# A change to a kernel

A Trainium2 kernel in raw Bass for eight cores. Each change is traced through the code before it is run; then its result is given, and at the end why.

## The inputs

From the reference program:

~~~python
kernel_name = 'mk_prb_d1_jaxref_1024_49d7ec'
~~~

The reference program's inputs, by name, type and shape, before any split over the cores:

~~~text
L0_attn_x: float32 [8, 2048, 1024]
L0_attn_norm_w: float32 [1024]
L0_attn_v_w: float32 [1024, 1024]
L0_attn_v_b: float32 [1024]
L0_attn_mx_w: float32 [3200, 1024]
L0_attn_mx_b: float32 [3200]
L0_attn_h_w: float32 [1024, 1024]
L0_attn_h_b: float32 [1024]
L0_attn_gamma: float32 [2, 128]
L0_attn_beta: float32 [2, 128]
L0_attn_alpha_rb: float32 [1, 128]
L0_attn_beta_rb: float32 [1, 128]
L0_attn_xproj_w: float32 [96, 1024]
L0_attn_dt_w: float32 [1024, 64]
L0_attn_dt_b: float32 [1024]
L0_attn_A_log: float32 [1024, 16]
L0_attn_D_p: float32 [1024]
L0_ffn_gate_w: float32 [1024, 64]
L0_ffn_shared_gate_w: float32 [1024, 1]
L0_ffn_shared_gate_up_w: float32 [1024, 4096]
L0_ffn_shared_down_w: float32 [2048, 1024]
L0_ffn_expert_gate_up_w: float32 [64, 1024, 1024]
L0_ffn_expert_down_w: float32 [64, 512, 1024]
~~~

## The kernel

This version passes the check below. Parts that the changes do not touch are left out, as marked.

~~~python
import numpy as np
import ml_dtypes
import concourse.bass as bass
import concourse.mybir as mybir
from concourse.bass import IndirectOffsetOnAxis
from concourse.bass_utils import run_bass_kernel_spmd
from contextlib import ExitStack
F32 = mybir.dt.float32
BF16 = mybir.dt.bfloat16
U32 = mybir.dt.uint32
AF = mybir.ActivationFunctionType
OP = mybir.AluOpType
AX = mybir.AxisListType
NCORES = 8
B, L, D = 8, 2048, 1024
# ... lines 16 to 18 left out
E = 64
CAP = 512
# ... lines 21 to 25 left out
NO = L // 128
DROP = 65536.0
def _host_arrays(inputs):
# ... lines 29 to 47 left out
    be = np.asarray(inputs["L0_attn_beta_rb"], f32).reshape(ZDIM)
# ... lines 49 to 54 left out
    a["sel"] = np.tile(np.eye(32, dtype=f32), (3, 1)).astype(ml_dtypes.bfloat16)
# ... lines 56 to 67 left out
    a["identity"] = np.eye(128, dtype=f32)
    a["identity_bf"] = np.eye(128, dtype=ml_dtypes.bfloat16)
    a["ones_f"] = np.ones((128, 128), f32)
# ... lines 71 to 77 stand in the diff
    ang = np.arange(L, dtype=np.float64)[:, None] * freqs[None, :]
    a["cos2"] = asc(np.concatenate([np.cos(ang).T, np.cos(ang).T], 0).astype(f32))
    a["sin2"] = asc(np.concatenate([-np.sin(ang).T, np.sin(ang).T], 0).astype(f32))
    return a
class Region:
    def __init__(self, tensor, start, words):
        self.t, self.off, self.end = tensor, start, start + words
    def raw(self, words):
        a = self.t[:, self.off:self.off + words]
        self.off += (words + 15) & ~15
        assert self.off <= self.end, (self.off, self.end)
        return a
    def f32(self, *shape):
        a = self.raw(int(np.prod(shape)))
        return a.rearrange("p (a c) -> p a c", a=shape[0]) if len(shape) == 2 else a
    def u32(self, *shape):
        return self.raw(int(np.prod(shape))).bitcast(U32)
    def bf(self, *shape):
        n = int(np.prod(shape))
        a = self.raw((n + 1) // 2).bitcast(BF16)[:, :n]
        return a.rearrange("p (a c) -> p a c", a=shape[0]) if len(shape) == 2 else a
def build_program():
# ... lines 100 to 103 left out
    def S(name):
        if name not in sem_table:
            sem_table[name] = spare.pop(0) if spare else stk.enter_context(nc.semaphore(name))
        return sem_table[name]
    din = {}
    def dram_in(name, shape, dt=F32):
        din[name] = nc.dram_tensor(name, list(shape), dt, kind="ExternalInput").ap()
        return din[name]
    x_own = dram_in("x_own", (L, D))
    for i in range(NCORES):
        dram_in(f"xr{i}", (1024, 2048))
    for nm, shp in [
# ... lines 116 to 121 left out
        ("gate_w", (128, 8 * E)), ("sg_w", (128, 8)), ("sgu_w", (16 * 128, 8 * 256)), ("sdown_w", (ISH, D)),
# ... lines 123 to 135 stand in the diff
    xn_own_d = dram_t("xn_own_d", (L, D), BF16)
    xn2T_d = dram_t("xn2T_d", (D, L))
    base_d = dram_t("base_d", (L, D))
    rT_d = dram_t("rT_d", (D, L))
    mxT_d = dram_t("mxT_d", (D, L), BF16)
    v_d = dram_t("v_d", (L, D), BF16)
    gtab_d = dram_t("gtab_d", (E * CAP, 1), U32)
    out_all = dram_t("out_all", (E * CAP, D), BF16)
    L_d = dram_t("L_d", (D, L))
    psum = stk.enter_context(nc.psum_tensor("psum", [128, 4096], F32))
    pb = [psum[:, i * 512:(i + 1) * 512] for i in range(8)]
    AR = 50688
    ar = stk.enter_context(nc.sbuf_tensor("ar", [128, AR], F32))
    def small(name, shape, dt=F32):
        return stk.enter_context(nc.sbuf_tensor(name, list(shape), dt))
    consts = []
# ... lines 152 to 155 left out
    c_ident = const("identity", (128, 128))
# ... lines 157 to 176 left out
    norm_w = const("norm_w", (128, 8))
# ... lines 178 to 180 left out
    s_rstd = s_rs[:, 0:NO]
    s_s2 = s_rs[:, NO:2 * NO]
    s_rp1 = s_rs[:, 2 * NO:3 * NO]
    s_nmr = small("s_nmr", (128, NO))
    s_qg = small("s_qg", (128, 1))
    s_qb = small("s_qb", (128, 1))
    s_gx = small("s_gx", (128, NO * 8), U32)
# ... lines 188 to 191 left out
    A = Region(ar, 0, AR - 1024)
    s_onesf = A.f32(128)
    s_onesb = c_onesb[:, :]
    s_tri = A.bf(128)
    s_before = A.bf(7, 128)
    s_gate = A.f32(8, E)
    s_gwc = A.bf(8, E)
    s_sgw = A.bf(8)
# ... lines 200 to 203 left out
    s_xnT = A.bf(8, L)
    at_x2T = A.off
    s_x2T = A.bf(8, L)
    at_xc = A.off
    s_xc = [A.f32(8, 512) for _ in range(2)]
    at_x2c = A.off
    s_x2c = A.f32(8, 512)
    at_vw = A.off
    s_vw = A.bf(8, D)
# ... lines 213 to 225 stand in the diff
    s_dg = [A.f32(128) for _ in range(6)]
    s_m8 = A.f32(8, 8)
    s_m8o = A.f32(NO, 8)
    s_ixo = A.u32(NO * 8)
# ... lines 230 to 232 left out
    s_masko = A.bf(NO, E)
    s_bse = A.f32(E)
    s_e512 = A.f32(E)
    s_pf = s_rep
    s_V = Region(ar, at_xnb, NO * E).f32(NO, E)
# ... lines 238 to 240 left out
    s_e8 = Region(ar, at_dg + 512, NO * 8).f32(NO, 8)
    s_ws = A.f32(NO)
    s_sg = A.f32(NO)
# ... lines 244 to 249 stand in the diff
    s_sdw = o.bf(16, D)
    o = Region(ar, at_x2c, 4096)
    s_wgu = [o.bf(8, 256) for _ in range(4)]
# ... lines 253 to 275 stand in the diff
    turn = {}
    for what, i in SEQ:
        if what in ("XP", "V", "UP", "DN"):
# ... lines 279 to 285 left out
    with nc.Block() as block:
# ... lines 287 to 289 left out
        def store_ln(s, i):
# ... lines 291 to 313 stand in the diff
            s.dma_start(out=s_before, in_=din["before"].rearrange("p (b c) -> p b c", b=7)).then_inc(S("const_in"), 16)
# ... lines 315 to 332 stand in the diff
                    if i >= 2:
                        s.wait_ge(S("pair_free"), turn["DN", i - 2] + 1)
                    s.dma_start(out=s_xb[i % 2], in_=x_own[i * 128:(i + 1) * 128, :]).then_inc(S(f"xb_in{i % 2}"), 16)
                    if i >= 1:
                        store_dn(s, i - 1)
            store_dn(s, NO - 1)
# ... lines 339 to 344 stand in the diff
        def _(g):
            g.dma_start(out=s_xt[0], in_=din["xr0"][0:128, :].rearrange("p (c t) -> p c t", c=8)).then_inc(S("xt_in0"), 16)
            g.dma_start(out=w_xp, in_=din["xproj_wT"].rearrange("(hc p) f -> p hc f", p=128)).then_inc(S("w_in"), 16)
# ... lines 348 to 357 stand in the diff
                if what == "R":
                    while loaded < min(64, 4 * i + 8):
                        if loaded >= 4:
                            g.wait_ge(S("r_pe"), loaded - 3)
                        b, q = divmod(loaded, 8)
# ... lines 363 to 374 stand in the diff
                elif what == "UP":
                    hf, f, sd = i
                    if hf == 0 and f == 0 and sd == 0:
                        g.wait_ge(S("v_pe"), NO)
                        g.wait_ge(S("xp_pe"), NXP)
                        g.dma_start(out=s_sdw, in_=din["sdown_w"].rearrange("(c p) d -> p c d", p=128)).then_inc(S("sdw_in"), 16)
                    u = 16 * hf + f + 3
                    if sd == 1 and 4 <= u < 32:
# ... lines 383 to 397 stand in the diff
            for h in range(8):
                mm = t.matmul(pb[6][:, 0:E], s_onesf, s_gate[:, h, :], start=(h == 0), stop=(h == 7))
            mm.then_inc(S("gm_pe"), 1)
# ... lines 401 to 425 stand in the diff
                        count_pe(t, i - 1)
                elif what == "XP":
                    n = turn[what, i]
# ... lines 429 to 436 stand in the diff
                    for h in range(8):
# ... lines 438 to 447 stand in the diff
                    t.wait_ge(S("xp_act"), i + 1)
                    for q in range(4):
                        n = turn[what, (i, q)]
                        free_pair(t, n)
                        for m in range(2):
                            mm = t.matmul(PAIR[n % 2][m][:, :], w_dt[0:64, 2 * q + m, :], s_dtin[0:64, i * 512:(i + 1) * 512],
                                          start=True, stop=True)
                        mm.then_inc(S("dt_pe"), 1)
# ... lines 456 to 467 left out
                elif what == "UP":
# ... lines 469 to 475 left out
                    for m in range(2):
                        for h in range(8):
                            mm = t.matmul(PAIR[n % 2][m][:, :], s_wgu[u % 4][:, h, m * 128:(m + 1) * 128], s_xnT[:, h, cols],
                                          start=(h == 0), stop=(h == 7))
                    mm.then_inc(S("up_pe"), 1)
                elif what == "DN":
# ... lines 482 to 486 left out
                    for d in range(2):
                        for f in range(16):
                            mm = t.matmul(PAIR[n % 2][d][:, :], s_act[:, f, (i % 8) * 128:(i % 8 + 1) * 128],
                                          s_sdw[:, f, d * 512:(d + 1) * 512], start=(f == 0), stop=(f == 15))
# ... lines 491 to 509 stand in the diff
                if what == "ST":
                    a.wait_ge(S("rr_dve"), i + 1)
                    c4 = slice(4 * i, 4 * i + 4)
                    a.activation(s_rs[:, 0:2 * NO].rearrange("p (a c) -> p a c", a=2)[:, :, c4], s_rr[:, :, c4], AF.Sqrt).then_inc(S("sq_act"), 1)
# ... lines 514 to 536 stand in the diff
                    a.wait_ge(S("xp_pe"), i + 1)
# ... lines 538 to 544 stand in the diff
                    for q in range(4):
# ... lines 546 to 549 left out
                        for m in range(2):
                            g8 = 2 * q + m
                            op = a.activation(s_xc[i % 2][:, g8, :], PAIR[n % 2][m][:, :], AF.Sigmoid, scale=-1.0,
                                              bias=s_ndtb[:, g8:g8 + 1])
# ... lines 554 to 571 left out
                elif what == "UP":
# ... lines 573 to 578 stand in the diff
                elif what == "DN":
                    a.wait_ge(S(f"xb_in{i % 2}"), 16 * (i // 2 + 1))
                    a.activation(s_xb[i % 2], s_xb[i % 2], AF.Identity, bias=s_nmr[:, i:i + 1],
                                 scale=s_rp1[:, i:i + 1]).then_inc(S("xb_act"), 1)
                elif what == "FW":
                    a.wait_ge(S("nb_dve"), 1)
                    for k in range(NO):
                        op = a.activation(s_e8[:, k, :], s_m8o[:, k, :], AF.Exp, bias=s_nb[:, k:k + 1],
                                          scale=s_rstd[:, k:k + 1], accum_out=s_ws[:, k:k + 1])
# ... lines 588 to 592 left out
        def _(v):
            chain = S("dve_chain")
            n = 0
            v.wait_ge(S("const_in"), 16 * NC)
            v.tensor_scalar(s_ndtb[:, :], dt_b[:, :], -1.0, None, OP.mult).then_inc(S("ndtb"), 1)
            v.tensor_scalar(s_qg[:, :], g0[:, :], sc128, None, OP.mult)
            v.tensor_scalar(s_qb[:, :], b0[:, :], sc128, None, OP.mult)
            v.tensor_scalar(s_e512, c_iota64[:, :], 512.0, None, OP.mult)
            v.wait_ge(S("gm_pe"), 1)
            v.scalar_tensor_tensor(s_gwc, pb[6][:, 0:E].unsqueeze(1).broadcast_to([128, 8, E]), -1.0 / D, s_gate,
                                   OP.mult, OP.add).then_inc(S("gwc"), 1)
# ... lines 604 to 612 stand in the diff
                        n += 1
                    v.wait_ge(chain, n)
                    c4 = slice(4 * i, 4 * i + 4)
                    mean = s_mv[:, c4, 0]
                    var = s_mv[:, c4, 1]
                    v.tensor_scalar(s_tmp[:, c4], var, EPS, None, OP.add).then_inc(chain, 1)
# ... lines 619 to 626 left out
                    v.tensor_scalar(s_tmp[:, c4], s_tmp[:, c4], EPS, None, OP.add).then_inc(chain, 1)
# ... lines 628 to 631 left out
                    v.tensor_scalar(s_rp1[:, c4], s_rstd[:, c4], 1.0, None, OP.add).then_inc(chain, 1)
# ... lines 633 to 656 stand in the diff
                    for j in range(8):
                        v.max(m8[:, j, :], pl[:, j * E:(j + 1) * E]).then_inc(chain, 1)
                    n += 8
                    v.wait_ge(chain, n)
                    for j in range(8):
                        v.match_replace(s_rep[:, j * E:(j + 1) * E], m8[:, j, :], pl[:, j * E:(j + 1) * E], -3e38).then_inc(chain, 1)
# ... lines 663 to 703 left out
                elif what == "DN":
# ... lines 705 to 707 left out
                    if i == 0:
                        v.wait_ge(S("sg_act"), 1)
                    if i >= 2:
                        v.wait_ge(S(f"bo_out{i % 2}"), 16 * (i // 2))
                    for d in range(2):
                        cols = slice(d * 512, (d + 1) * 512)
                        op = v.scalar_tensor_tensor(s_bo[i % 2][:, cols], PAIR[nn % 2][d][:, :], s_sg[:, i:i + 1],
# ... lines 715 to 744 stand in the diff
                        q = 8 * i + j
                        if j >= 2:
                            v.wait_ge(chain, n - 1)
                        v.scalar_tensor_tensor(s_sc[j % 2], c_iota64[:, :], s_ixf[:, q:q + 1], s_V[:, i, :],
                                               OP.is_equal, OP.mult, accum_out=s_slot[:, q:q + 1]).then_inc(chain, 1)
                        n += 1
                    v.wait_ge(chain, n)
                    v.tensor_copy(s_gx[:, 8 * i:8 * i + 8], s_slot[:, 8 * i:8 * i + 8]).then_inc(S("gx"), 1)
                elif what == "FW":
# ... lines 754 to 761 left out
                    v.scalar_tensor_tensor(s_w8[:, :], s_slot, DROP, s_e8.rearrange("p k j -> p (k j)"),
                                           OP.is_lt, OP.mult).then_inc(chain, 1)
                    n += 1
    A = Region(ar, 0, AR - 1024)
# ... lines 766 to 769 left out
    s_xB = A.f32(1024)
# ... lines 771 to 778 stand in the diff
    s_eact = [A.bf(4, 512) for _ in range(2)]
# ... lines 780 to 785 stand in the diff
    PB, PC = psum[:, 0:1024], psum[:, 1024:2048]
    PG, PU, PT, PO = pb[4], pb[5], pb[6], pb[7]
    def scan_step(r):
        ph, q = divmod(r, 64)
        nn, g = divmod(q, 4)
        gh, c2 = divmod(ph, 2)
        return ph, c2, nn, g, (4 * gh + g) * NST + nn
    with nc.Block() as block:
        def load_uL(s, ph):
            gh, c2 = divmod(ph, 2)
            cols = slice(c2 * 1024, (c2 + 1) * 1024)
# ... lines 797 to 904 left out
        def _(s):
            for sem in of_first:
                s.sem_clear(sem)
            for half in range(2):
                if half:
                    s.wait_ge(S("gt_pe"), half)
                s.dma_start(out=s_gtraw, in_=gtab_d[half * 16384:(half + 1) * 16384, :].rearrange(
                    "(g i) x -> g (i x)", g=128)).then_inc(S("gt_in"), 16)
# ... lines 913 to 918 stand in the diff
            for q in range(2):
# ... lines 920 to 924 left out
            gather(g, last, 0)
            for ex in range(E):
                if ex + 1 < E:
                    gather(g, last, ex + 1)
# ... lines 929 to 934 stand in the diff
                t.wait_ge(S("gt_in"), 16 * (half + 1))
                if half:
                    t.wait_ge(S("gt_sb"), half)
                t.transpose(PT[:, 0:128], s_gtraw.bitcast(F32), c_ident[:, :]).then_inc(S("gt_pe"), 1)
# ... lines 939 to 1000 left out
        def _(v):
# ... lines 1002 to 1004 left out
            for r in range(NU):
# ... lines 1006 to 1032 left out
                v.tensor_tensor(s_hy, s_hh, PC, OP.mult).then_inc(S("scan_hy"), 1)
# ... lines 1034 to 1036 left out
                    v.wait_ge(S("scan_cry"), 64 * (ph // 2 + 1))
# ... lines 1038 to 1064 stand in the diff
    s_xh = [A.f32(512) for _ in range(2)]
# ... lines 1066 to 1069 left out
    s_snm = A.f32(NO)
# ... lines 1071 to 1089 stand in the diff
    PU, PH, PC, PT = pb[4], pb[5], pb[6], pb[7]
# ... lines 1091 to 1095 left out
    for G in range(5):
# ... lines 1097 to 1105 left out
    with nc.Block() as block:
        def load_g(s, G):
            s.dma_start(out=s_mxT[0], in_=mxT_d.rearrange("(g p) t -> p g t", p=128)[
                :, :, G * 512:(G + 1) * 512]).then_inc(S("mxg_in"), 16)
        def store(s, q):
            i, d = divmod(q, 2)
            s.wait_ge(S("fin"), q + 1)
            s.dma_start(out=y_out[i * 128:(i + 1) * 128, d * 512:(d + 1) * 512], in_=s_o[q % 2]).then_inc(S(f"y_out{q % 2}"), 16)
# ... lines 1114 to 1121 stand in the diff
            s.dma_start(out=s_bs[1][0:1, :], in_=din["hb_row"][:, 512:1024]).then_inc(S("brow_in"), 16)
            for cc in range(4):
                if cc:
                    s.wait_ge(S("rot"), 4 * cc)
                s.dma_start(out=s_csn, in_=din["cos2"][:, cc * 512:(cc + 1) * 512]).then_inc(S("cs_in"), 16)
                s.dma_start(out=s_sn2, in_=din["sin2"][:, cc * 512:(cc + 1) * 512]).then_inc(S("cs_in"), 16)
# ... lines 1128 to 1134 left out
            for what, i in ORDER:
# ... lines 1136 to 1147 left out
                elif what == "UH":
                    if i == 0:
                        s.wait_ge(S("b3_in"), 48)
                    for d in range(2):
# ... lines 1152 to 1154 left out
                        cols = slice(d * 512, (d + 1) * 512)
# ... lines 1156 to 1164 left out
                s.wait_ge(S(f"y_out{p}"), 16 * 16)
# ... lines 1166 to 1173 stand in the diff
            last = g.to_reg(E * CAP - 1)
            g.wait_ge(S("p1_pe"), NP1)
            for q in range(3):
                g.memset(s_crow[q], 0.0).then_inc(S("crow_zero"), 1)
# ... lines 1178 to 1426 left out
        before = np.zeros((128, 7, 128), ml_dtypes.bfloat16)
# ... lines 1428 to 1434 left out
~~~

## The check

Each version is built for the chip and then run in the instruction-level simulator with its race detector on. The run must end, and the outputs must be finite and agree with the reference within bounds. A version can fail by a data race, a semaphore race, a deadlock, NaN or inf, wrong values, a read of memory that it has not written, or a refusal by the build. The simulator fills memory that was never written with NaN and refuses most reads of bytes that still belong to an earlier tile.

## Change 1, to the kernel above

~~~diff
--- before.py
+++ after.py
@@ -71,7 +71,8 @@
     a["ones_bf"] = np.ones((128, 128), ml_dtypes.bfloat16)
     a["tri_excl_bf"] = np.triu(np.ones((128, 128), f32), 1).astype(ml_dtypes.bfloat16)
     a["diagmask_bf"] = np.triu(np.full((128, 128), -1e30, f32), 1).astype(ml_dtypes.bfloat16)
-    a["tokid"] = (np.arange(NO)[None, :] * 128 + np.arange(128)[:, None]).astype(np.uint32)
+    a["iota_bf"] = np.broadcast_to(np.arange(32, dtype=f32), (128, 32)).astype(ml_dtypes.bfloat16)
+    a["row1"] = np.arange(1, 129, dtype=f32).reshape(128, 1)
     a["iota64_row"] = np.broadcast_to(np.arange(64, dtype=f32), (128, 64)).copy()
     half = ZDIM // 2
     freqs = np.exp(np.arange(half, dtype=np.float64) * (-np.log(10000.0) / half))
@@ -123,13 +124,12 @@
         ("egu_w", (E, D, 2 * IEXP)), ("edown_w", (E, IEXP, D)),
         ("identity", (128, 128)), ("ones_f", (128, 128)),
         ("iota64_row", (128, 64)), ("mxb_row", (1, MXF)), ("hb_row", (1, D)),
-        ("cos2", (128, L)), ("sin2", (128, L)), ("cpool", (128, 8)),
+        ("cos2", (128, L)), ("sin2", (128, L)), ("cpool", (128, 8)), ("row1", (128, 1)),
     ]:
         dram_in(nm, shp)
     for nm, shp in [("tri_excl_bf", (128, 128)), ("ones_bf", (128, 128)), ("identity_bf", (128, 128)), ("diagmask_bf", (128, 128)),
-                    ("before", (128, 7 * 128)), ("sel", (96, 32))]:
+                    ("before", (128, 7 * 128)), ("iota_bf", (128, 32)), ("sel", (96, 32))]:
         dram_in(nm, shp, BF16)
-    dram_in("tokid", (128, NO), U32)
     y_out = nc.dram_tensor("y", [L, D], F32, kind="ExternalOutput").ap()
     def dram_t(name, shape, dt=F32):
         return nc.dram_tensor(name, list(shape), dt).ap()
@@ -213,13 +213,14 @@
     s_xt = [A.bf(8, 256) for _ in range(4)]
     at_xn = A.off
     s_xn = [A.f32(D) for _ in range(3)]
-    s_xn += [Region(ar, at_vw + q * D, D).f32(D) for q in range(4)]
+    s_xn += [Region(ar, at_xc + q * D, D).f32(D) for q in range(8)]
+    NX = len(s_xn)
     at_xnb = A.off
     s_xnb = [A.bf(D) for _ in range(2)]
     s_bn = [A.f32(2, 6) for _ in range(2)]
     s_mv = A.f32(NO, 2)
-    s_tok = A.u32(NO)
-    s_none = A.u32(E * CAP // 128)
+    s_row1 = A.f32(1)
+    s_iotab = A.bf(32)
     s_rr = A.f32(2, NO)
     s_tmp = A.f32(NO)
     at_dg = A.off
@@ -244,6 +245,15 @@
     s_bcs = [A.f32(512) for _ in range(2)]
     s_vo = [a.bitcast(BF16) for a in s_bcs]
     s_s1 = [Region(ar, at_dg, 512).f32(512), s_gate.rearrange("p h e -> p (h e)")]
+    o = Region(ar, at_xn, 3072)
+    s_oh = []
+    for _ in range(2):
+        s_oh.append((o.bf(32, 16), o.bf(32, 32), o.bf(32, 32), o.bf(32, 16)))
+    s_tab = Region(ar, at_xn + 256, 1024).f32(1024)
+    o = Region(ar, at_xn, 2048)
+    s_rnd, s_hif = [o.f32(NO, E) for _ in range(2)]
+    s_hi = Region(ar, at_dg, 512).bf(NO, E)
+    s_lo = s_gate.rearrange("p h e -> p (h e)").bitcast(BF16).rearrange("p (k e) -> p k e", k=NO)
     o = Region(ar, at_xc, 8192)
     s_act = o.bf(16, 1024)
     o = Region(ar, at_x2T, 8192)
@@ -253,23 +263,23 @@
     o = Region(ar, at_vw, 4096)
     s_xb = [o.f32(D) for _ in range(2)]
     s_bo = [o.f32(D) for _ in range(2)]
-    late = [(s_onesf, "ones_f"), (s_tri, "tri_excl_bf"), (s_tok, "tokid")]
+    late = [(s_onesf, "ones_f"), (s_tri, "tri_excl_bf"), (s_row1, "row1"), (s_iotab, "iota_bf")]
     NC = len(consts) + len(late) + 2
     SEQ = []
     SEQ += [("ST", 0), ("ST", 1), ("LN", 0), ("R", 0), ("ST", 2), ("LN", 1), ("R", 1), ("ST", 3), ("LN", 2), ("LN", 3)]
-    SEQ += [("XP", tc) for tc in range(4)] + [("G", 0)]
+    SEQ += [("P", 0)] + [("XP", tc) for tc in range(4)] + [("G", 0)]
     main = []
     for tc in range(4):
         main += [("DT", tc)] + [("V", 4 * tc + i) for i in range(4)]
     for hf in range(2):
         main += [("UP", (hf, f, s)) for f in range(16) for s in range(2)]
         main += [("DN", 8 * hf + k) for k in range(8)]
-    side = [("R", g) for g in range(2, 16)] + [("FB", 0)] + [("F", k) for k in range(NO)] + [("FW", 0)]
-    due = [3 * (g + 1) for g in range(14)] + [44] + [46 + k for k in range(NO)] + [64]
+    side = [(3 * (g + 1), ("R", g + 2)) for g in range(14)] + [(44, ("FB", 0))] + [(46 + k, ("F", k)) for k in range(NO)]
+    side += [(1 + n // 2, ("T", divmod(n, NO))) for n in range(2 * NO)] + [(64, ("FW", 0))]
+    side.sort(key=lambda d: d[0])
     for i, m in enumerate(main):
-        while side and due[0] <= i:
-            SEQ.append(side.pop(0))
-            due.pop(0)
+        while side and side[0][0] <= i:
+            SEQ.append(side.pop(0)[1])
         SEQ.append(m)
     assert not side
     PAIR = [(pb[1], pb[2]), (pb[3], pb[4])]
@@ -291,23 +301,23 @@
             cols = slice(i * 512, (i + 1) * 512)
             s.wait_ge(S("x2_dve"), 8 * (i + 1))
             s.dma_start(out=xn2T_d.rearrange("(h p) t -> p h t", p=128)[:, :, cols], in_=s_x2c).then_inc(S("x2_out"), 16)
-            if i < 2:
-                s.wait_ge(S("xnT_act"), i + 1)
-                for h in range(2):
-                    s.dma_start(out=s_xc[i][:, :, h * 256:(h + 1) * 256],
-                                in_=din["xr0"][(2 * (i + 2) + h) * 128:(2 * (i + 2) + h + 1) * 128, :].rearrange(
-                                    "p (c t) -> p c t", c=8)).then_inc(S(f"xc_in{i}"), 16)
+        def load_x(s, i):
+            for k in range(4 * i, 4 * i + 4):
+                if k >= NX:
+                    s.wait_ge(S("ln_pe"), 8 * ((k - NX) // 4 + 1))
+                s.dma_start(out=s_xn[k % NX], in_=x_own[k * 128:(k + 1) * 128, :]).then_inc(S(f"x_in{k % 2}"), 16)
         def store_dn(s, k):
             s.wait_ge(S("pair_free"), turn["DN", k] + 1)
             s.dma_start(out=base_d[k * 128:(k + 1) * 128, :], in_=s_bo[k % 2]).then_inc(S(f"bo_out{k % 2}"), 16)
         def count_pe(t, i):
             t.wait_ge(S("r_mask"), i + 1)
             if i == 2:
-                t.wait_ge(S("x2_dve"), 32)
+                t.wait_ge(S("sg_act"), 1)
             t.matmul(pb[0][:, :], s_before[:, i // 2 - 1, :], s_mask[i % 2], start=(i == 2), stop=(i == 15)).then_inc(S("cnt_pe"), 1)
         @block.sync
         def _(s):
-            for tt, src in consts:
+            load_x(s, 0)
+            for tt, src in consts[0::2]:
                 s.dma_start(out=tt[:, :], in_=src).then_inc(S("const_in"), 16)
             for tt, nm in late:
                 s.dma_start(out=tt, in_=din[nm]).then_inc(S("const_in"), 16)
@@ -315,18 +325,17 @@
             s.dma_start(out=s_gate, in_=din["gate_w"].rearrange("p (h e) -> p h e", h=8)).then_inc(S("const_in"), 16)
             for what, i in SEQ:
                 if what == "ST":
-                    for k in range(4 * i, 4 * i + 4):
-                        if k >= 7:
-                            s.wait_ge(S("xn_act"), k - 6)
-                        s.dma_start(out=s_xn[k % 7], in_=x_own[k * 128:(k + 1) * 128, :]).then_inc(S(f"x_in{k % 7}"), 16)
-                    if i == 0:
-                        for q in range(2):
-                            for h in range(2):
-                                s.dma_start(out=s_xc[q][:, :, h * 256:(h + 1) * 256],
-                                            in_=din["xr0"][(2 * q + h) * 128:(2 * q + h + 1) * 128, :].rearrange(
-                                                "p (c t) -> p c t", c=8)).then_inc(S(f"xc_in{q}"), 16)
+                    if i:
+                        load_x(s, i)
                 elif what == "LN":
                     store_ln(s, i)
+                elif what == "T" and i[1] == NO - 1:
+                    h = i[0]
+                    s.wait_ge(S("tab_dve"), h + 1)
+                    for e in range(8):
+                        s.dma_start(out=gtab_d.rearrange("(g e p i) x -> e p g (i x)", g=8, e=8, p=16)[e][:, 4 * h:4 * h + 4, :],
+                                    in_=s_tab.bitcast(U32).rearrange("p (g c) -> p g c", g=4)[
+                                        e * 16:(e + 1) * 16, :, e * 32:(e + 1) * 32]).then_inc(S("tab_out"), 16)
                 elif what == "DN":
                     if i == 0:
                         s.wait_ge(S("v_pe"), NO)
@@ -339,6 +348,7 @@
             for p in range(2):
                 s.wait_ge(S(f"bo_out{p}"), 16 * 8)
             s.wait_ge(S("x2_out"), 16 * 4)
+            s.wait_ge(S("tab_out"), 16 * 16)
             for p in range(2):
                 s.wait_ge(S(f"xno_out{p}"), 16 * 8)
         @block.gpsimd
@@ -348,10 +358,6 @@
             g.dma_start(out=w_dt[0:64], in_=din["dt_wT"].rearrange("r (c f) -> r c f", c=8)).then_inc(S("w_in"), 16)
             g.dma_start(out=s_sgw, in_=din["sg_w"]).then_inc(S("w_in"), 16)
             g.dma_start(out=w_vb[0:1], in_=din["v_b"]).then_inc(S("w_in"), 16)
-            last = g.to_reg(E * CAP - 1)
-            g.memset(s_none, L).then_inc(S("none_set"), 1)
-            g.wait_ge(S("none_set"), 1)
-            g.dma_start(out=gtab_d.rearrange("(p i) x -> p (i x)", p=128), in_=s_none).then_inc(S("none_out"), 16)
             g.wait_ge(S("const_in"), 16 * NC)
             loaded = 1
             for n, (what, i) in enumerate(SEQ):
@@ -363,12 +369,14 @@
                         g.dma_start(out=s_xt[loaded % 4], in_=din[f"xr{b}"][q * 128:(q + 1) * 128, :].rearrange(
                             "p (c t) -> p c t", c=8)).then_inc(S(f"xt_in{loaded % 4}"), 16)
                         loaded += 1
-                elif what == "LN" and i == 3:
-                    g.wait_ge(S("xn_act"), NO)
-                    g.dma_start(out=s_vw, in_=din["v_wT"].rearrange("(c p) d -> p c d", p=128)).then_inc(S("vw_in"), 16)
+                elif what == "LN":
+                    g.wait_ge(S("x2_dve"), 8 * (i + 1))
+                    g.tensor_copy(s_x2T[:, :, i * 512:(i + 1) * 512], s_x2c).then_inc(S("x2T_set"), 1)
+                    if i == 0:
+                        g.dma_start(out=s_vw, in_=din["v_wT"].rearrange("(c p) d -> p c d", p=128)).then_inc(S("vw_in"), 16)
                 elif what == "DT" and i == 0:
                     g.wait_ge(S("x2_out"), 16 * 4)
-                    g.wait_ge(S("x2_act"), 4)
+                    g.wait_ge(S("x2T_set"), 4)
                     for u in range(4):
                         g.dma_start(out=s_wgu[u], in_=din["sgu_w"][u * 128:(u + 1) * 128, :].rearrange(
                             "p (c f) -> p c f", c=8)).then_inc(S(f"wgu_in{u}"), 16)
@@ -383,15 +391,6 @@
                         g.wait_ge(S("up_pe"), 2 * (u - 3))
                         g.dma_start(out=s_wgu[u % 4], in_=din["sgu_w"][(u % 16) * 128:(u % 16 + 1) * 128, :].rearrange(
                             "p (c f) -> p c f", c=8)).then_inc(S(f"wgu_in{u % 4}"), 16)
-                elif what == "F":
-                    g.wait_ge(S("gx"), i + 1)
-                    if i == 0:
-                        g.wait_ge(S("none_out"), 16)
-                    for j in range(8):
-                        g.indirect_dma_start(gtab_d, IndirectOffsetOnAxis(s_gx[:, 8 * i + j:8 * i + j + 1], 0),
-                                             s_tok[:, i:i + 1], None, bounds_check=last,
-                                             oob_is_err=False).then_inc(S("gtab_out"), 16)
-            g.wait_ge(S("gtab_out"), 128 * NO)
         @block.tensor
         def _(t):
             t.wait_ge(S("const_in"), 16 * NC)
@@ -401,25 +400,36 @@
             for what, i in SEQ:
                 if what == "ST":
                     if i >= 2:
-                        t.wait_ge(S("x2_dve"), 8 * (i - 1))
-                    for k in range(4):
-                        for m in range(3):
-                            n = 12 * i + 3 * k + m
-                            t.wait_ge(S("dg_act"), n + 1)
-                            t.matmul(pb[3 * (i % 2) + m][:, k * 128:(k + 1) * 128], s_onesf, s_dg[n % 6],
-                                     start=True, stop=True).then_inc(S("bc_pe"), 1)
+                        t.wait_ge(S("s2_act"), i - 1)
+                    for k in range(4 * i, 4 * i + 4):
+                        t.wait_ge(S("dg_act"), k + 1)
+                        t.matmul(pb[5 * (i % 2)][:, (k % 4) * 128:(k % 4 + 1) * 128], s_onesf, s_dg[k % 6],
+                                 start=True, stop=True).then_inc(S("bc_pe"), 1)
+                elif what == "LN":
+                    t.wait_ge(S("xn_act"), 4 * (i + 1))
+                    for h in range(8):
+                        n = 8 * i + h
+                        if n >= 4:
+                            t.wait_ge(S("xnT_act"), n - 3)
+                            t.wait_ge(S("x2_dve"), n - 3)
+                        for k in range(4):
+                            mm = t.transpose(pb[1 + n % 4][:, k * 128:(k + 1) * 128],
+                                             s_xn[(4 * i + k) % NX][:, h * 128:(h + 1) * 128], c_ident[:, :])
+                        mm.then_inc(S("ln_pe"), 1)
                 elif what == "R":
                     if i < 2:
                         t.wait_ge(S("gwc"), 1)
                     else:
-                        t.wait_ge(S("r_mask"), i - 1)
+                        t.wait_ge(S("r_mask"), i)
+                    if i == 1:
+                        t.wait_ge(S("r_mask"), 1)
                     for q in range(4):
                         c = 4 * i + q
                         t.wait_ge(S(f"xt_in{c % 4}"), 16 * (c // 4 + 1))
                         for sub in range(2):
                             j = 2 * q + sub
                             for h in range(8):
-                                mm = t.matmul(pb[6 + i % 2][:, j * E:(j + 1) * E], s_xt[c % 4][:, h, sub * 128:(sub + 1) * 128],
+                                mm = t.matmul(pb[7][:, j * E:(j + 1) * E], s_xt[c % 4][:, h, sub * 128:(sub + 1) * 128],
                                               s_gwc[:, h, :], start=(h == 0), stop=(h == 7))
                         mm.then_inc(S("r_pe"), 1)
                     if i >= 3:
@@ -429,8 +439,9 @@
                     if i == 0:
                         t.wait_ge(S("w_in"), 16 * 4)
                         t.wait_ge(S("x2_dve"), 32)
+                        t.wait_ge(S("xnT_act"), 32)
                     free_pair(t, n)
-                    t.wait_ge(S("x2_act"), i + 1)
+                    t.wait_ge(S("x2T_set"), i + 1)
                     a, b = PAIR[n % 2]
                     for h in range(8):
                         t.matmul(a[0:64, :], w_xp[:, h, 0:64], s_x2T[:, h, i * 512:(i + 1) * 512], start=(h == 0), stop=(h == 7))
@@ -438,10 +449,11 @@
                         mm = t.matmul(b[0:96, :], w_xp[:, h, 64:160], s_x2T[:, h, i * 512:(i + 1) * 512], start=(h == 0), stop=(h == 7))
                     mm.then_inc(S("xp_pe"), 1)
                 elif what == "G":
-                    t.wait_ge(S("xnT_act"), 4)
+                    t.wait_ge(S("xnT_act"), 32)
+                    t.wait_ge(S("x2_dve"), 32)
                     for k in range(NO):
                         for h in range(8):
-                            mm = t.matmul(pb[5][:, k:k + 1], s_xnT[:, h, k * 128:(k + 1) * 128], s_sgw[:, h:h + 1],
+                            mm = t.matmul(pb[0][:, k:k + 1], s_xnT[:, h, k * 128:(k + 1) * 128], s_sgw[:, h:h + 1],
                                           start=(h == 0), stop=(h == 7))
                     mm.then_inc(S("g_pe"), 1)
                 elif what == "DT":
@@ -491,19 +503,40 @@
                     mm.then_inc(S("dn_pe"), 1)
                 elif what == "FB":
                     count_pe(t, 15)
+                elif what == "P":
+                    t.wait_ge(S("r_mask"), 2)
+                    t.wait_ge(S("x2_dve"), 32)
                     for k in range(NO):
-                        if k == 0:
-                            t.wait_ge(S("sg_act"), 1)
-                        if k == 8:
-                            t.wait_ge(S("base_dve"), 1)
-                        out = pb[5 if k < 8 else 0][:, (k % 8) * E:(k % 8 + 1) * E]
+                        out = pb[5 + k // 8][:, (k % 8) * E:(k % 8 + 1) * E]
                         mm = t.matmul(out, s_tri, s_masko[:, k, :], start=True, stop=(k == 0))
                         for j in range(k):
                             mm = t.matmul(out, s_onesb, s_masko[:, j, :], start=False, stop=(j == k - 1))
                         if k % 8 == 7:
                             mm.then_inc(S("pos_pe"), 1)
+                elif what == "T":
+                    h, k = i
+                    n = NO * h + k
+                    hi, lo, lov, hik = s_oh[n % 2]
+                    t.wait_ge(S("oh_dve"), n + 1)
+                    if h and k == 0:
+                        t.wait_ge(S("tab_dve"), h)
+                    if k == 0:
+                        for b in range(2):
+                            t.matmul(pb[5 + b], hi[:, 0:8, :].rearrange("p e c -> p (e c)"), hik.rearrange("p e c -> p (e c)"),
+                                     start=True, stop=False)
+                    for g in range(4):
+                        out = psum[:, 2560 + g * 256:2560 + (g + 1) * 256]
+                        e8 = slice(8 * g, 8 * g + 8)
+                        mm = t.matmul(out, hi[:, e8, :].rearrange("p e c -> p (e c)"), lov[:, e8, :].rearrange("p e c -> p (e c)"),
+                                      start=False, stop=False)
+                        if k:
+                            mm = t.matmul(out, hik[:, e8, :].rearrange("p e c -> p (e c)"),
+                                          lo[:, e8, :].rearrange("p e c -> p (e c)"), start=False, stop=(k == NO - 1 and g % 2 == 1))
+                    mm.then_inc(S("tab_pe"), 1)
         @block.scalar
         def _(a):
+            for tt, src in consts[1::2]:
+                a.dma_start(out=tt[:, :], in_=src).then_inc(S("const_in"), 16)
             a.wait_ge(S("const_in"), 16 * NC)
             a.activation(s_expA[:, :], A_log[:, :], AF.Exp)
             for what, i in SEQ:
@@ -514,23 +547,27 @@
                     a.wait_ge(S("stat"), i + 1)
                     for k in range(4):
                         kt = 4 * i + k
-                        for m, st in enumerate((s_rstd, s_nmr, s_s2)):
-                            n = 3 * kt + m
-                            if n >= 6:
-                                a.wait_ge(S("bc_pe"), n - 5)
-                            a.activation(s_dg[n % 6], c_ident[:, :], AF.Identity, scale=st[:, kt:kt + 1]).then_inc(S("dg_act"), 1)
+                        if kt >= 6:
+                            a.wait_ge(S("bc_pe"), kt - 5)
+                        a.activation(s_dg[kt % 6], c_ident[:, :], AF.Identity, scale=s_s2[:, kt:kt + 1]).then_inc(S("dg_act"), 1)
                         if kt >= 2:
                             a.wait_ge(S(f"xno_out{kt % 2}"), 16 * (kt // 2))
-                        a.activation(s_xnb[kt % 2], s_xn[kt % 7], AF.Identity, bias=s_nmr[:, kt:kt + 1],
+                        a.activation(s_xnb[kt % 2], s_xn[kt % NX], AF.Identity, bias=s_nmr[:, kt:kt + 1],
+                                     scale=s_rstd[:, kt:kt + 1]).then_inc(S("xnb_act"), 1)
+                        a.wait_ge(S("xnb_act"), kt + 1)
+                        a.activation(s_xn[kt % NX], s_xn[kt % NX], AF.Identity, bias=s_nmr[:, kt:kt + 1],
                                      scale=s_rstd[:, kt:kt + 1]).then_inc(S("xn_act"), 1)
-                        a.wait_ge(S("xn_act"), kt + 1)
                         a.dma_start(out=xn_own_d[kt * 128:(kt + 1) * 128, :], in_=s_xnb[kt % 2]).then_inc(S(f"xno_out{kt % 2}"), 16)
                 elif what == "LN":
                     cols = slice(i * 512, (i + 1) * 512)
-                    a.wait_ge(S("xnT_dve"), i + 1)
-                    a.copy(s_xnT[:, :, cols], s_xc[i % 2]).then_inc(S("xnT_act"), 1)
-                    a.wait_ge(S("x2_dve"), 8 * (i + 1))
-                    a.copy(s_x2T[:, :, cols], s_x2c).then_inc(S("x2_act"), 1)
+                    a.wait_ge(S("bc_pe"), 4 * (i + 1))
+                    if i >= 2:
+                        a.wait_ge(S("x2_dve"), 8 * (i - 1))
+                    a.copy(s_bcs[i % 2], pb[5 * (i % 2)][:, :]).then_inc(S("s2_act"), 1)
+                    for h in range(8):
+                        n = 8 * i + h
+                        a.wait_ge(S("ln_pe"), n + 1)
+                        a.copy(s_xnT[:, h, cols], pb[1 + n % 4][:, :]).then_inc(S("xnT_act"), 1)
                 elif what == "XP":
                     n = turn[what, i]
                     pa = PAIR[n % 2][0]
@@ -538,7 +575,7 @@
                     a.copy(s_dtin[0:64, i * 512:(i + 1) * 512], pa[0:64, :]).then_inc(S("xp_act"), 1)
                 elif what == "G":
                     a.wait_ge(S("g_pe"), 1)
-                    a.activation(s_sg, pb[5][:, 0:NO], AF.Sigmoid).then_inc(S("sg_act"), 1)
+                    a.activation(s_sg, pb[0][:, 0:NO], AF.Sigmoid).then_inc(S("sg_act"), 1)
                 elif what == "DT":
                     if i == 0:
                         a.wait_ge(S("pair_free"), NXP)
@@ -573,6 +610,8 @@
                     n = turn[what, i]
                     u = UPN[i]
                     a.wait_ge(S("up_pe"), u + 1)
+                    if u == 0:
+                        a.wait_ge(S("tab_pe"), 2 * NO)
                     if u >= 2:
                         a.wait_ge(S("pair_free"), turn["UP", UPS[u - 2]] + 1)
                     a.activation(s_s1[u % 2], PAIR[n % 2][0][:, :], AF.Silu).then_inc(S("up_act"), 1)
@@ -604,9 +643,9 @@
             for what, i in SEQ:
                 if what == "ST":
                     for k in range(4 * i, 4 * i + 4):
-                        v.wait_ge(S(f"x_in{k % 7}"), 16 * (k // 7 + 1))
+                        v.wait_ge(S(f"x_in{k % 2}"), 16 * (k // 2 + 1))
                         for m in range(2):
-                            v.bn_stats(s_bn[k % 2][:, m, :], s_xn[k % 7][:, m * 512:(m + 1) * 512]).then_inc(chain, 1)
+                            v.bn_stats(s_bn[k % 2][:, m, :], s_xn[k % NX][:, m * 512:(m + 1) * 512]).then_inc(chain, 1)
                         n += 2
                         v.wait_ge(chain, n)
                         v.bn_aggr(s_mv[:, k, :], s_bn[k % 2]).then_inc(chain, 1)
@@ -633,24 +672,17 @@
                     n += 1
                     v.scalar_tensor_tensor(s_nmr[:, c4], mean, -1.0, s_rstd[:, c4], OP.mult, OP.mult).then_inc(S("stat"), 1)
                 elif what == "LN":
-                    x = s_xc[i % 2]
-                    v.wait_ge(S(f"xc_in{i % 2}"), 32 * (i // 2 + 1))
-                    v.wait_ge(S("bc_pe"), 12 * (i + 1))
-                    bk = 3 * (i % 2)
-                    wide = [pb[bk + m][:, :].unsqueeze(1).broadcast_to([128, 8, 512]) for m in range(2)]
-                    v.tensor_tensor(x, x, wide[0], OP.mult).then_inc(chain, 1)
-                    n += 1
-                    v.wait_ge(chain, n)
-                    v.tensor_tensor(x, x, wide[1], OP.add).then_inc(S("xnT_dve"), 1)
-                    v.wait_ge(S("xnT_dve"), i + 1)
+                    v.wait_ge(S("s2_act"), i + 1)
                     if i:
                         v.wait_ge(S("x2_out"), 16 * i)
-                        v.wait_ge(S("x2_act"), i)
+                        v.wait_ge(S("x2T_set"), i)
                     for h in range(8):
-                        v.scalar_tensor_tensor(s_x2c[:, h, :], x[:, h, :], norm_w[:, h:h + 1], pb[bk + 2][:, :],
+                        n8 = 8 * i + h
+                        v.wait_ge(S("ln_pe"), n8 + 1)
+                        v.scalar_tensor_tensor(s_x2c[:, h, :], pb[1 + n8 % 4][:, :], norm_w[:, h:h + 1], s_bcs[i % 2],
                                                OP.mult, OP.mult).then_inc(S("x2_dve"), 1)
                 elif what == "R":
-                    pl = pb[6 + i % 2]
+                    pl = pb[7]
                     m8 = s_m8 if i >= 2 else s_m8o[:, 8 * i:8 * i + 8, :]
                     mask = s_mask[i % 2] if i >= 2 else s_masko[:, 8 * i:8 * i + 8, :]
                     v.wait_ge(S("r_pe"), 4 * (i + 1))
@@ -715,30 +747,80 @@
                                                     s_xb[i % 2][:, cols], OP.mult, OP.add)
                     op.then_inc(S("pair_free"), 1)
                 elif what == "FB":
-                    for p in range(2):
-                        v.wait_ge(S(f"xno_out{p}"), 16 * 8)
                     v.wait_ge(S("cnt_pe"), 14)
                     v.reduce_sum(s_bse, pb[0][:, :].rearrange("p (j e) -> p e j", j=8), AX.X).then_inc(S("base_dve"), 1)
                     v.tensor_copy(s_ixf, s_ixo).then_inc(chain, 1)
                     n += 1
                     v.wait_ge(S("base_dve"), 1)
                     for b in range(2):
-                        pos = pb[5 if b == 0 else 0][:, :].rearrange("p (j e) -> p j e", j=8)
                         pf = s_pf.rearrange("p (j e) -> p j e", j=8)
                         V = s_V[:, 8 * b:8 * b + 8, :]
-                        v.wait_ge(S("pos_pe"), b + 1)
                         v.wait_ge(chain, n)
-                        v.tensor_tensor(pf, pos, s_bse.unsqueeze(1).broadcast_to([128, 8, E]), OP.add).then_inc(chain, 1)
+                        v.tensor_tensor(pf, V, s_bse.unsqueeze(1).broadcast_to([128, 8, E]), OP.add).then_inc(chain, 1)
                         n += 1
                         v.wait_ge(chain, n)
                         v.tensor_scalar(pf, pf, float(CAP), DROP, OP.is_ge, OP.mult).then_inc(chain, 1)
                         n += 1
                         v.wait_ge(chain, n)
-                        v.tensor_tensor(pf, pf, pos, OP.add).then_inc(chain, 1)
+                        v.tensor_tensor(V, pf, V, OP.add).then_inc(chain, 1)
                         n += 1
                         v.wait_ge(chain, n)
-                        v.tensor_tensor(V, pf, s_e512.unsqueeze(1).broadcast_to([128, 8, E]), OP.add).then_inc(chain, 1)
+                        v.tensor_tensor(V, V, s_e512.unsqueeze(1).broadcast_to([128, 8, E]), OP.add).then_inc(chain, 1)
                         n += 1
+                elif what == "P":
+                    for p in range(2):
+                        v.wait_ge(S(f"xno_out{p}"), 16 * 8)
+                    for b in range(2):
+                        v.wait_ge(S("pos_pe"), b + 1)
+                        v.tensor_copy(s_V[:, 8 * b:8 * b + 8, :], pb[5 + b].rearrange("p (j e) -> p j e", j=8)).then_inc(chain, 1)
+                    n += 2
+                    v.wait_ge(S("xn_act"), NO)
+                    v.wait_ge(chain, n)
+                    v.tensor_scalar(s_rnd, s_V, -15.5, 1.0 / 32.0, OP.add, OP.mult).then_inc(chain, 1)
+                    n += 1
+                    v.wait_ge(chain, n)
+                    v.tensor_scalar(s_rnd, s_rnd, 12582912.0, None, OP.add).then_inc(chain, 1)
+                    n += 1
+                    v.wait_ge(chain, n)
+                    v.tensor_scalar(s_hif, s_rnd, -12582912.0, None, OP.add).then_inc(chain, 1)
+                    n += 1
+                    v.wait_ge(chain, n)
+                    v.scalar_tensor_tensor(s_lo, s_hif, -32.0, s_V, OP.mult, OP.add).then_inc(chain, 1)
+                    v.tensor_scalar(s_rnd, s_masko, -100.0, 100.0, OP.mult, OP.add).then_inc(chain, 1)
+                    n += 2
+                    v.wait_ge(chain, n)
+                    v.tensor_tensor(s_hi, s_hif, s_rnd, OP.add).then_inc(chain, 1)
+                    n += 1
+                    v.wait_ge(chain, n)
+                elif what == "T":
+                    h, k = i
+                    q = NO * h + k
+                    hi, lo, lov, hik = s_oh[q % 2]
+                    e32 = slice(32 * h, 32 * h + 32)
+                    if q >= 2:
+                        v.wait_ge(S("tab_pe"), q - 1)
+                    if h and k == 0:
+                        v.wait_ge(S("tab_out"), 16 * 8)
+                    v.tensor_tensor(hi, s_hi[:, k, e32].unsqueeze(2).broadcast_to([128, 32, 16]),
+                                    s_iotab[:, 0:16].unsqueeze(1).broadcast_to([128, 32, 16]), OP.is_equal).then_inc(chain, 1)
+                    v.tensor_tensor(lo, s_lo[:, k, e32].unsqueeze(2).broadcast_to([128, 32, 32]),
+                                    s_iotab[:, 0:32].unsqueeze(1).broadcast_to([128, 32, 32]), OP.is_equal).then_inc(chain, 1)
+                    n += 2
+                    v.wait_ge(chain, n)
+                    v.tensor_scalar(hik, hi, 128.0 * k, None, OP.mult).then_inc(chain, 1)
+                    n += 1
+                    v.wait_ge(chain, n)
+                    v.tensor_scalar(lov, lo, s_row1[:, 0:1], None, OP.mult).then_inc(S("oh_dve"), 1)
+                    if k == NO - 1:
+                        tb = psum[:, 2560:3584]
+                        v.wait_ge(S("tab_pe"), q + 1)
+                        v.tensor_scalar(s_tab, tb, 0.0, float(L + 1), OP.is_equal, OP.mult).then_inc(chain, 1)
+                        n += 1
+                        v.wait_ge(chain, n)
+                        v.scalar_tensor_tensor(s_tab, tb, -1.0, s_tab, OP.add, OP.add).then_inc(chain, 1)
+                        n += 1
+                        v.wait_ge(chain, n)
+                        v.tensor_copy(s_tab.bitcast(U32), s_tab).then_inc(S("tab_dve"), 1)
                 elif what == "F":
                     v.wait_ge(chain, n)
                     for j in range(8):
@@ -771,8 +853,10 @@
     s_hh = A.f32(1024)
     s_hy = A.f32(1024)
     s_mxo = A.bf(1024)
+    at_wg = A.off
     s_wg = [A.bf(8, 1024) for _ in range(3)]
     s_wd = [A.bf(4, 1024) for _ in range(2)]
+    at_braw = A.off
     s_braw = [A.bf(4, 1024) for _ in range(2)]
     s_bufT = [A.bf(8, 512) for _ in range(2)]
     s_es1 = [A.f32(512) for _ in range(2)]
@@ -780,6 +864,9 @@
     s_eout = [A.bf(1024) for _ in range(3)]
     s_gtraw = A.u32(128)
     s_gtT = A.u32(256)
+    w_r = Region(ar, at_wg + 4096, 4096).bf(8, 1024)
+    w_z = Region(ar, at_wg + 8192, 512).bf(8, 128)
+    s_mxT = [Region(ar, at_braw, 2048).bf(8, 512), Region(ar, at_wg + 8704, 2048).bf(8, 512)]
     NU = 4 * E
     of_first = [sem for name, sem in sem_table.items()
                 if name.rstrip("0123") not in ("xt_in", "w_in", "vw_in", "wgu_in", "sdw_in", "gtab_out", "none_out")]
@@ -913,6 +1000,14 @@
             load_uL(s, 0)
             for ph in range(1, 4):
                 load_uL(s, ph)
+            mxv = mxT_d.rearrange("(g p) t -> p g t", p=128)
+            s.wait_ge(S("mx_out"), 16 * 12)
+            for tc in range(2):
+                if tc == 0:
+                    s.wait_ge(S("et_pe"), 4 * (E - 1))
+                else:
+                    s.wait_ge(S("eg_pe"), 8 * (E - 1))
+                s.dma_start(out=s_mxT[tc], in_=mxv[:, :, tc * 512:(tc + 1) * 512]).then_inc(S(f"mxT_in{tc}"), 16)
         @block.gpsimd
         def _(g):
             last = g.to_reg(L - 1)
@@ -929,6 +1024,10 @@
                 if 2 <= ex + 1 < E:
                     load_wg(g, ex + 1)
                 load_wd(g, ex)
+            mw = din["mx_wT"].rearrange("(c p) f -> p c f", p=128)
+            g.wait_ge(S("eg_pe"), 8 * (E - 1))
+            g.dma_start(out=w_z, in_=mw[:, :, D:D + 128]).then_inc(S("wz_in"), 16)
+            g.dma_start(out=w_r, in_=mw[:, :, D + 128:2 * D + 128]).then_inc(S("wr_in"), 16)
         @block.tensor
         def _(t):
             for half in range(2):
@@ -1038,27 +1137,27 @@
                 v.wait_ge(S("scan_hy"), r + 1)
                 v.tensor_tensor(s_ya[:, g, :], s_ya[:, g, :], s_hy, OP.add).then_inc(S("scan_ya"), 1)
             gated(v, NU - 1)
-    A = Region(ar, 0, AR)
+    A = Region(ar, 0, at_wg + 4096)
     w_u = A.bf(8, 1024)
     w_hx = A.bf(8, 1024)
     w_h = A.bf(8, 1024)
-    s_mxT = [A.bf(8, 512)]
     s_vv = A.bf(16, 1024)
     s_qT = A.bf(L)
     s_kT = A.bf(L)
     s_aT = A.bf(L)
-    s_bT = A.bf(L)
-    s_rp = [A.f32(512) for _ in range(3)]
-    s_b3 = A.bf(2 * D)
+    s_crow = [Region(ar, at_wg + 4096 + 2048 * q, 2048).bf(4, 1024) for q in range(3)]
+    A = Region(ar, at_wg + 10752, at_braw - at_wg - 10752)
     at_at = A.off
     s_at = A.bf(16, 512)
+    s_rp = [A.f32(512) for _ in range(3)]
+    A = Region(ar, at_braw + 2048, AR - at_braw - 2048)
+    s_bT = A.bf(L)
+    s_b3 = A.bf(2 * D)
     at_p32 = A.off
     s_p32 = A.f32(L)
     s_pbf = A.bf(L)
     at_hro = A.off
     s_hro = A.bf(8, 512)
-    at_crow = A.off
-    s_crow = [A.bf(4, 1024) for _ in range(3)]
     s_wdg = A.bf(8, 128)
     s_bs = [A.f32(512) for _ in range(2)]
     at_xh = A.off
@@ -1071,19 +1170,15 @@
     s_sum = A.f32(NO)
     s_rsm = A.f32(NO)
     o = Region(ar, at_at, 4096)
-    s_mxT.append(o.bf(8, 512))
     s_rst = [o.f32(512) for _ in range(3)]
     s_z1 = o.f32(512)
     o = Region(ar, at_p32, 2048)
     s_csn = o.f32(512)
     s_sn2 = o.f32(512)
     s_t1b = o.f32(512)
-    o = Region(ar, at_crow, 6144)
-    w_z = o.bf(8, 128)
-    w_r = o.bf(8, 1024)
     s_brow = Region(ar, at_hro, 2 * D).f32(2 * D)
     s_bhi = Region(ar, at_xh, 3 * D).bf(3, 2 * D)
-    for name in ["wz_in", "wr_in", "wu_in", "crow_in0", "crow_in1", "crow_in2"]:
+    for name in ["wu_in", "crow_in0", "crow_in1", "crow_in2"]:
         S(name)
     spare += of_first
     SB = psum[:, 0:2048]
@@ -1114,8 +1209,6 @@
         @block.sync
         def _(s):
             mxv = mxT_d.rearrange("(g p) t -> p g t", p=128)
-            for tc in range(2):
-                s.dma_start(out=s_mxT[tc], in_=mxv[:, :, tc * 512:(tc + 1) * 512]).then_inc(S(f"mxT_in{tc}"), 16)
             s.dma_start(out=s_brow[0:1, 0:D], in_=din["mxb_row"][:, 0:D]).then_inc(S("brow_in"), 16)
             s.dma_start(out=s_brow[0:1, D:2 * D], in_=din["mxb_row"][:, 2 * D + 128:3 * D + 128]).then_inc(S("brow_in"), 16)
             s.dma_start(out=s_bs[0][0:1, :], in_=din["hb_row"][:, 0:512]).then_inc(S("brow_in"), 16)
@@ -1166,8 +1259,6 @@
         @block.gpsimd
         def _(g):
             mw = din["mx_wT"].rearrange("(c p) f -> p c f", p=128)
-            g.dma_start(out=w_z, in_=mw[:, :, D:D + 128]).then_inc(S("wz_in"), 16)
-            g.dma_start(out=w_r, in_=mw[:, :, D + 128:2 * D + 128]).then_inc(S("wr_in"), 16)
             g.dma_start(out=w_u, in_=mw[:, :, 0:D]).then_inc(S("wu_in"), 16)
             g.dma_start(out=w_hx, in_=mw[:, :, 2 * D + 128:3 * D + 128]).then_inc(S("wu_in"), 16)
             g.dma_start(out=w_h, in_=din["h_wT"].rearrange("(c p) d -> p c d", p=128)).then_inc(S("wu_in"), 16)
~~~

### Trace

1. Hunks in order.
 - Host arrays: `tokid` goes; `iota_bf` (128,32) and `row1` (128,1) come, with matching `dram_in` lines.
 - SBUF: `s_xn` becomes 3 slots plus 8 at `at_xc`, so `NX` = 11. `s_tok` and `s_none` go; `s_row1` and `s_iotab` come. New aliases: `s_oh`, `s_tab`, `s_rnd`, `s_hif`, `s_hi`, `s_lo`.
 - `SEQ`: new `P` and 32 `T` items.
 - sync: `load_x` on `x_in{k % 2}`, half of the constants, `T` stores on `tab_out`.
 - gpsimd: the table scatter goes; `s_x2T` copy and earlier `s_vw` load come.
 - PE: `ST` in pb0/pb5, `LN` transposes in pb1 to pb4, `R` in pb7, `G` in pb0, `P` in pb5/pb6, `T` in pb5/pb6.
 - ACT: one diagonal per token block, in-place normalisation of `s_xn`, copies from PSUM, a `tab_pe` wait in `UP`.
 - DVE: `LN` reads PSUM; `P`, `T`, `FB` rewritten.
 - Second and third blocks: early `w_z`, `w_r`, `s_mxT` loads and a new third-block layout.

2. `s_xn` space. The 8 extra slots of 1024 words cover `at_xc`..`at_xc+8192`, exactly the two `s_xc` buffers of 4096 words, which `LN` no longer uses. `w_dt`/`DT` work on `s_xc` starts after `XP`, which waits `x2_dve` 32 and `xnT_act` 32. The alias closes. `s_vw` is no longer shared with `s_xn`, so its load after `LN 0` closes too.

3. Slot reuse in `load_x`. For k = 11 the wait is `ln_pe` 8*((0)//4+1) = 8, and slot 0 belongs to group 0. For k = 14, slot 3, also 8. For k = 15, slot 4, group 1, 16. All transposes of the group have completed then. ACT's in-place write precedes them through `xn_act`. Reuse closes.

4. Load completion. The old line was `S(f"x_in{k % 7}")` with seven buffers, one semaphore per slot. The new lines are `s.dma_start(out=s_xn[k % NX], ...).then_inc(S(f"x_in{k % 2}"), 16)` and, on DVE, `v.wait_ge(S(f"x_in{k % 2}"), 16 * (k // 2 + 1))`.
 By hand: `load_x(s, 0)` issues k = 0,1,2,3 with no wait between. k = 0 and k = 2 both add 16 to `x_in0`. DVE waits `x_in0` >= 16 for k = 0, while k = 2 is in flight.
 Could k = 2 meet the wait for k = 0? Nothing on sync holds k = 2 back. `load_x(s, 1)` then issues k = 4..7, again without a wait because k < 11, so up to four loads can share `x_in0`.
 The Trainium skill's DMA page states that completion is not FIFO per issuing engine, and that two DMAs in flight on one semaphore can fill the count before the earlier one has landed; it asks for one semaphore per in-flight slot. So `x_in0` >= 16 does not prove `s_xn[0]` landed, and `v.bn_stats(..., s_xn[0] ...)` follows directly. Finding: a wait that different increments can meet.

5. Is there another guard on k = 0? DVE first waits `const_in` for 16*NC, but that counts other DMAs and orders nothing of k = 0. Sharing one queue is no guard either. The finding stands.

6. `LN` banks. PE writes pb[1+n%4] and raises `ln_pe`. ACT runs `a.copy(s_xnT[:, h, cols], pb[1 + n % 4][:, :])` after `ln_pe` n+1. DVE runs `scalar_tensor_tensor(... pb[1 + n8 % 4] ...)` after the same `ln_pe` value. For n = 0 both read pb1 and neither waits for the other.
 The Trainium skill's PSUM page says a ScalarE read with a VectorE read of one bank and quadrant collides. That is a second hazard: a bank conflict, if the detector counts two reads. PE reuse is guarded by `xnT_act` n-3 and `x2_dve` n-3, so no write is involved.

7. `ST` banks: pb0 for even i, pb5 for odd. i = 2 waits `s2_act` 1, so ACT has copied pb0. `s_bcs` i = 2 waits `x2_dve` 8, i = 3 waits 16. `s_dg` slot reuse: kt = 6 waits `bc_pe` 1. This closes. `G` in pb0 waits `x2_dve` 32, which follows `s2_act` 4; `count_pe` i = 2 waits `sg_act`. This closes.

8. Order of queues. `R` i waits `r_mask` i for pb7 (i = 1 waits 1). DVE `LN` i waits `x2T_set` i, raised by gpsimd at its `LN` i - 1, which waits `x2_dve` 8i. sync's `ST 2` needs `ln_pe` 8, from `LN 0` that precedes it in `SEQ`. No cycle appears.

9. `P`. pb5/pb6 are written after `r_mask` 2 and `x2_dve` 32. `s_V` waits both `xno_out` totals. `s_rnd`, `s_hif` occupy `at_xn`..+2048 after all transposes. (pos-15.5)/32 rounds to 0 for pos 0 and 31, to 1 for 32; `lo` is 0..31, `hi` at most 163 with the 100 offset, exact in bf16. Unselected tokens match no hi below 16. This closes.

10. `T`. One `s_oh` set is 256+512+512+256 = 1536 words; two fill 3072. At k = 0, `hik` is zero and the `start=True` matmul clears both banks to zero. Later g blocks add hi*(row+1) and 128k*lo, sums up to 2048 in fp32. `s_tab` at +256..+1280 covers lo/lov of set 0 only, after `tab_pe` q+1; q = 16 waits `tab_out` 128, with all eight DMAs counted in full. pb5/pb6 restart waits `tab_dve` 1. Empty entries become -1+2049 = 2048 = L. The store indices (g, e, p, i) give expert 8g+e and slot 32p+i. `UP` u = 0 waits `tab_pe` 32; the last `T` is due at main index 16, before `UP` at 20. This closes.

11. Later blocks. `w_r` uses `s_wg[1]`, `w_z` and `s_mxT[1]` use `s_wg[2]`; expert 63 uses slot 0. `s_mxT[0]` uses `s_braw[0]`, last for expert 62. The increments of `et_pe`, `eg_pe` and `mx_out` are left out, so those counts are not judged. `s_at` plus `s_rp` is 4096+1536 = 5632 words, exactly `at_braw - at_wg - 10752`. `s_crow` overlays `w_r`, `w_z`, `s_mxT[1]`, zeroed after `p1_pe` NP1.

12. Ranking. The `x_in{k % 2}` sharing is met at the very first `bn_stats` wait, on every schedule, since k = 0 and k = 2 are unordered. The pb1 double read in `LN` comes later and depends on two reads being reported. The forecast is a semaphore race on `x_in0`; the remaining doubt is whether loads of one queue are taken as ordered.

Verdict before the run: it fails with a semaphore race (chance of passing: 27 in 100).

### Result

The version failed with a semaphore race.

~~~text
SemaphoreRace: DVE (I-5047) waits for semaphore $100 x_in0 >= 48, which can be met by SP (I-66) (incremented it to 48) and also by SP (I-68) (incremented it to 64): on hardware the wait may pass after either.
~~~

## Trying a fix

Step 4 found this fault. The DVE wait `x_in0 >= 48` is for k = 4. SP I-66, raising it to 48, is that load; I-68, raising it to 64, is k = 6, unordered with it. One semaphore per group, awaited in full at 64, leaves no uncounted increment.

~~~diff
--- before.py
+++ after.py
@@ -306,5 +306,5 @@
                 if k >= NX:
                     s.wait_ge(S("ln_pe"), 8 * ((k - NX) // 4 + 1))
-                s.dma_start(out=s_xn[k % NX], in_=x_own[k * 128:(k + 1) * 128, :]).then_inc(S(f"x_in{k % 2}"), 16)
+                s.dma_start(out=s_xn[k % NX], in_=x_own[k * 128:(k + 1) * 128, :]).then_inc(S(f"x_in{i}"), 16)
         def store_dn(s, k):
             s.wait_ge(S("pair_free"), turn["DN", k] + 1)
@@ -644,5 +644,5 @@
                 if what == "ST":
                     for k in range(4 * i, 4 * i + 4):
-                        v.wait_ge(S(f"x_in{k % 2}"), 16 * (k // 2 + 1))
+                        v.wait_ge(S(f"x_in{i}"), 64)
                         for m in range(2):
                             v.bn_stats(s_bn[k % 2][:, m, :], s_xn[k % NX][:, m * 512:(m + 1) * 512]).then_inc(chain, 1)
~~~

Each of the four groups has exactly four loads of 16, so 64 is reached only when all have landed, and nothing raises that semaphore again. Slot reuse still waits on `ln_pe` of an earlier group, so no cycle arises. Two more semaphores are needed, fewer than the seven of the old loads. What may remain is the double PSUM read in `LN`, or the partial `mx_out` wait in the second block, whose increments are not printed. Chance of passing: 66 in 100.

The patched version failed with a data race.

~~~text
PsumBankConflict: PSUM bank conflict (core 0): DVE READ(psum) and the earlier Activation READ(psum) both use PSUM bank 1, partitions 0-31, and nothing orders them: the earlier instruction is Activation instruction #47 and engine DVE is only synchronized with Activation instructions through #46. Two engines may not access one 2048-byte PSUM bank within the same 32-partition quadrant at the same time, reads included and whether or not their bytes overlap (here partitions 0-127 on Activation and 0-127 on DVE): the bank is one single-ported RAM per partition and the hardware does not arbitrate. On trn2 the NEFF runs to completion and NRT reports TRAINIUM_NC_ERROR_TYPE_PSUM_COLLISION (NRT_EXEC_COMPLETED_WITH_ERR, code 1004), a colliding read can return corrupted data and a colliding Activation or DVE write is mostly dropped; measured for every pairing of a PE write, an Activation read or write and a DVE read or write in one block, clean across quadrants and across banks. Order the two with a semaphore wait, or put them on different banks. (neuron-cc's scheduler fences such pairs, in a pas
~~~

### A second try, on top of the first

The first fault is gone: the run no longer reports `x_in0`. Another that it hid now shows, the one that step 6 named as a second hazard. In `LN`, PE raises `ln_pe` to n+1. ACT then runs `a.copy(s_xnT[:, h, cols], pb[1 + n % 4][:, :])`, and DVE reads the same bank in the `scalar_tensor_tensor` that writes `s_x2c[:, h, :]`. Bank 1 is n % 4 = 0. In the loop over `h` both queues wait only for `ln_pe`, and DVE is ordered with Activation through #46 and not with its read #47. The end of the message is cut. The change set it off by moving both readers from `s_xc` to PSUM. A repair can order the two reads of each bank. ACT already precedes DVE through `s2_act`, and raises `xnT_act` once for each copy, so DVE can wait for `xnT_act` at n8+1. The same line in the loop covers all four banks.

~~~diff
--- before.py
+++ after.py
@@ -680,4 +680,5 @@
                         n8 = 8 * i + h
                         v.wait_ge(S("ln_pe"), n8 + 1)
+                        v.wait_ge(S("xnT_act"), n8 + 1)
                         v.scalar_tensor_tensor(s_x2c[:, h, :], pb[1 + n8 % 4][:, :], norm_w[:, h:h + 1], s_bcs[i % 2],
                                                OP.mult, OP.mult).then_inc(S("x2_dve"), 1)
~~~

`xnT_act` n8+1 is raised when the ACT copy of that bank completes, so the DVE read follows it. While DVE reads one bank, ACT may copy the next, which is another bank. No cycle forms: ACT waits only for `ln_pe` and for `x2_dve` of a group two back, and PE waits four transposes back. No semaphore or space is added. The remaining risk is a fault further on, in `T`, in left-out lines or in the early `s_mxT` loads. Chance of passing: 72 in 100.

The patched version passed the check.

The pass shows that the checker finds neither race any more; the patched version was not run on a chip. Both hunks cure their faults: `bn_stats` of a group's first block waits for all four loads, and ACT and DVE no longer overlap on one bank. The kept `ln_pe` wait is redundant. "ACT waits only for" is false: in `LN` it also waits `bc_pe` 4 * (i + 1).

## Why change 1 failed

Two rules decide the case. The first is in the Trainium skill's DMA page: increments of two DMAs in flight can fill one count, and stale data was seen on trn2. Before the change each of the seven slots had its own semaphore, `x_in{k % 7}`, and a load with k >= 7 first waited for `xn_act` k - 6, so one slot's load was never in flight beside its next. A chip could therefore read stale `s_xn` in `bn_stats`, whether or not the checker objects.

The second is in the skill's PSUM page: two engines may not access one bank in one quadrant at the same time, two reads included. Before the change DVE alone read PSUM in `LN`, and ACT copied from `s_xc` after `xnT_dve`. A chip could return wrong values to either reader.

The trace in hindsight. The forecast was right, and step 4 decided it: same semaphore, several loads in flight, no wait between them. It named k = 0 and k = 2 at 16; the reported pair is a later one on the same semaphore.

Step 5 goes too far in saying that the `const_in` wait "orders nothing of k = 0". Sync issues constants such as `ones_f`, which has 128 partitions, after `load_x(s, 0)`. By the DMA page an engine's semaphore increment lands only after every earlier write of that engine, so the full `const_in` count also covers blocks 0 to 3. Step 12's "met at the very first `bn_stats` wait, on every schedule" falls with it: blocks 4 and 6 are issued after the constants.

Step 6 left open whether two reads would be reported. The run after the first patch settled that: they are, and the fault had been hidden behind the first. Step 11 left counts unjudged; the patched version passed with them as they stand.

To carry over. When a change deepens a buffer ring, check that its load semaphores and their wait counts follow the number of loads that can be in flight: a semaphore per slot, or one per group that is awaited in full. When it moves a shared input from SBUF to PSUM, check that readers on two engines that use one bank in the same 32-partition quadrant are ordered too.
